# Gated fp8 cross product, layer norm and top-2 mixture-of-experts feed-forward

A Trainium2 kernel in raw Bass, and a series of changes to it. Each change is traced through the code, then its result is given.

For each of four batches the kernel centres and scales x, rounds x and the context to fp8 steps, multiplies them on the tensor engine and adds the gated product to x. A second normalisation gives `xn`, which feeds the router logits and, as two fp16 halves, the rows that the experts gather. Routing picks two experts per token, places tokens in 640 slots per expert, and a loop over eight experts gathers rows, runs both matmuls as three fp16 products and scatters the gated sums into `out`. Every engine runs its own program. Counting semaphores order them, including the reuse of the PSUM banks `mm1`, `mm2`, `marks_ps` and `xT_ps` and of the shared SBUF buffer `region`.

## The inputs

The reference program's inputs, by name, type and shape:

~~~text
x: float32 [4, 512, 512]
ctx_2048: float32 [4, 512, 512]
g_xattn: float32 [1]
g_ffn: float32 [1]
L0_ffn_Wg: float32 [512, 8]
L0_ffn_w1: float32 [8, 512, 2048]
L0_ffn_w2: float32 [8, 2048, 512]
~~~

## The kernel

This version passes the check below.

~~~python
from contextlib import ExitStack
import concourse.bass as bass
from concourse import mybir
F32 = mybir.dt.float32
F16 = mybir.dt.float16
I32 = mybir.dt.int32
ALU = mybir.AluOpType
ACT = mybir.ActivationFunctionType
X = mybir.AxisListType.X
P = 128
B, T, D = 4, 512, 512
E, F = 8, 2048
S = B * T
C = 640
MT = T // P
NT = S // P
KD = D // P
NF = F // P
NS = C // P
HALF = C // 2
EPS = 1e-5
FP8_MAX = 448.0
ACT_EPS, W_EPS = 1e-4, 1e-6
EXPONENT = 0x7F800000
TOP_MANTISSA = 0x00400000
SNAP = 2.0 ** 20
SNAP_MIN = 1.5 * 2.0 ** 14
W_TOP = 32.0
W_LEAST = 2.0 ** -100
GATE_SCALE = 2.0 ** 14
SKIP = 4096.0
def need(eng, sem, value):
    if not isinstance(value, int) or value > 0:
        eng.wait_ge(sem, value)
def alone(eng, sem):
    eng.sem_inc(sem, 1)
class Chain:
    def __init__(self, eng, sem, base, steps):
        self.eng, self.sem, self.base, self.steps, self.n = eng, sem, base, steps, 0
    def step(self, ins):
        ins.then_inc(self.sem, 1)
        self.n += 1
        self.eng.wait_ge(self.sem, self.base + self.n)
    def end(self):
        assert self.n == self.steps, (self.n, self.steps)
def build(nc, x, ctx_in, g_xattn, g_ffn, wg, w1, w2, out, xsplit):
    with ExitStack() as stack:
        def sb(name, shape, dt):
            return stack.enter_context(nc.sbuf_tensor(name, shape, dt))
        def ps(name, shape, dt):
            return stack.enter_context(nc.psum_tensor(name, shape, dt))
        def sem(name):
            return stack.enter_context(nc.semaphore(name))
        x_t = x.rearrange("b (m p) d -> p (b m) d", p=P)
        ctx_t = ctx_in.rearrange("b (m p) d -> b p m d", p=P)
        out_t = out.rearrange("b (m p) d -> b p m d", p=P)
        out_rows = out.rearrange("b t d -> (b t) d")
        xsplit_t = xsplit.rearrange("(b m p) c -> b p m c", p=P, m=MT)
        w1_t = w1.rearrange("e (k p) f -> e p k f", p=P)
        w2_t = w2.rearrange("e (f p) d -> e p f d", p=P)
        wg_t = wg.rearrange("(k p) e -> p k e", p=P)
        w1_stage = sb("w1_stage", [P, KD, F], F32)
        w2_stage = sb("w2_stage", [P, NF, D], F32)
        w1_split = sb("w1_split", [P, 2, KD, F], F16)
        KB = 256
        region = sb("region", [P, 102 * KB], F32)
        def cut(start_kib, kib, dt=F32):
            piece = region[:, start_kib * KB:(start_kib + kib) * KB]
            return piece if dt == F32 else piece.bitcast(dt)
        w2_split = cut(0, 32, F16).rearrange("p (h f d) -> p h f d", h=2, f=NF)
        hidden = cut(32, 40, F16).rearrange("p (h f c) -> p h f c", h=2, f=NF)
        xT = cut(72, 10, F16).rearrange("p (j c) -> p j c", j=2 * KD)
        x_slots = cut(82, 10, F16).rearrange("p (s c) -> p s c", s=NS)
        acc = cut(92, 10).rearrange("p (s d) -> p s d", s=NS)
        x_all = cut(0, 32).rearrange("p (i d) -> p i d", i=NT)
        xq = cut(32, 8)
        snap = cut(40, 8)
        cq = cut(48, 8)
        xqT = cut(56, 8).rearrange("p (k t) -> p k t", k=KD)
        cqT = cut(64, 8).rearrange("p (k t) -> p k t", k=KD)
        xn = cut(72, 8).rearrange("p (m d) -> p m d", m=MT)
        xn_split = cut(80, 8, F16).rearrange("p (m h d) -> p m h d", m=MT, h=2)
        xnT = cut(88, 8).rearrange("p (k t) -> p k t", k=KD)
        logits, prob, chosen, count_a, count_b, pos = (
            cut(96, 3)[:, j * NT * E:(j + 1) * NT * E].rearrange("p (i e) -> p i e", i=NT) for j in range(6))
        ident32 = cut(99, 1)[:, 0:P]
        ident16 = sb("ident16", [P, P], F16)
        before = sb("before", [P, P], F16)
        ones16 = sb("ones16", [P, P], F16)
        lower_e = sb("lower_e", [P, E, E], F32)
        slot_iota = sb("slot_iota", [P, C], F16)
        wg_sb = sb("wg_sb", [P, KD, E], F32)
        gains = sb("gains", [P, 2], F32)
        tanhs = sb("tanhs", [P, 2], F32)
        bn = sb("bn", [P, MT, 6], F32)
        mv = sb("mv", [P, MT, 2], F32)
        neg_mean = sb("neg_mean", [P, MT], F32)
        var_eps = sb("var_eps", [P, MT], F32)
        std = sb("std", [P, MT], F32)
        std2 = sb("std2", [P, MT], F32)
        rstd = sb("rstd", [P, MT], F32)
        bn2 = sb("bn2", [P, MT, 6], F32)
        mv2 = sb("mv2", [P, MT, 2], F32)
        shift = sb("shift", [P, MT], F32)
        var_eps2 = sb("var_eps2", [P, MT], F32)
        std_b = sb("std_b", [P, MT], F32)
        std2_b = sb("std2_b", [P, MT], F32)
        rstd_b = sb("rstd_b", [P, MT], F32)
        x_top = sb("x_top", [P, MT, KD], F32)
        x_safe = sb("x_safe", [P, MT, KD], F32)
        x_deq = sb("x_deq", [P, MT, KD], F32)
        x_up = sb("x_up", [P, MT, KD], F32)
        c_top = sb("c_top", [P, MT * KD], F32)
        c_all = sb("c_all", [P, MT * KD], F32)
        c_deq = sb("c_deq", [P, MT, KD], F32)
        c_up = sb("c_up", [P, MT * KD], F32)
        chosen16 = sb("chosen16", [P, NT, E], F16)
        row_a = sb("row_a", [P, NT], F32)
        slots = sb("slots", [P, E, NT], F32)
        marks = sb("marks", [P, E, NT, 3], F16)
        slot_now = sb("slot_now", [P, NT], F32)
        marks_now = sb("marks_now", [P, NT, 3], F16)
        onehot = sb("onehot", [P, 2, C], F16)
        found = sb("found", [P, NS, 3], F32)
        empty = sb("empty", [P, NS], F32)
        row_next = sb("row_next", [P, NS], I32)
        back_next = sb("back_next", [P, NS], I32)
        back_now = sb("back_now", [P, NS], I32)
        gate_next = sb("gate_next", [P, NS], F32)
        gate_now = sb("gate_now", [P, NS], F32)
        top1 = sb("top1", [P, NF], F32)
        top2 = sb("top2", [P, KD], F32)
        peak = sb("peak", [P, 2], F32)
        peak_all = sb("peak_all", [P, 2], F32)
        unit = sb("unit", [P, 2], F32)
        w_scale = sb("w_scale", [P, 2], F32)
        w_unscale = sb("w_unscale", [P, 2], F32)
        above = cut(32, 4).rearrange("p (i e f) -> p i e f", i=NT, e=E)
        equal = cut(36, 4).rearrange("p (i e f) -> p i e f", i=NT, e=E)
        mm1 = [ps(f"mm1_{i}", [P, 2, 512], F32) for i in range(2)]
        mm2 = [ps(f"mm2_{i}", [P, D], F32) for i in range(2)]
        marks_ps = ps("marks_ps", [P, 512], F32)
        xT_ps = ps("xT_ps", [P, 2 * KD, P], F16)
        turn = [mm1[k // 2][:, k % 2, :] for k in range(KD)]
        prod = [mm2[0][:, :], mm2[1][:, :], xT_ps[:, :, :].rearrange("p j t -> p (j t)").bitcast(F32), marks_ps[:, :]]
        xT_banks = [xT_ps, mm2[0][:, :].bitcast(F16).rearrange("p (j t) -> p j t", j=2 * KD)]
        logit_ps = marks_ps[:, 0:MT * E].rearrange("p (m e) -> p m e", m=MT)
        within_ps = marks_ps[:, 0:NT * E].rearrange("p (i e) -> p i e", i=NT)
        total_ps = mm1[0][:, 0, 0:NT * E].rearrange("p (i e) -> p i e", i=NT)
        found_ps = marks_ps[:, 0:NS * 3].rearrange("p (s c) -> p s c", s=NS)
        names = """x_first x_rest ctx_landed consts_in w1_in0 w1_in1 w1_in2 w1_in3 w2_in0 w2_in1
        w2_in2 w2_in3 rows_out split_out split_free const_base consts tanh_ready
        x_up_ready x_upped c_up_ready c_upped x_rounded ln1 var1 std1_ready centred ctop ctop_all xq_ready cq_ready xT_turned cT_turned xqT_ready
        cqT_ready prod_done prod_read ln2 var2 std2_ready norm_scale xn_ready xn_hi split_ready
        xnT_turned xnT_ready logits_done logits_read route exp_in exp_out chosen_ready counts_done
        pool_passed dve_passed picked onehot_ready found_done found_read idx_ready
        peak1_in peak1_out peak2_in peak2_out scale1_ready scale2_ready scaling
        peaked now_ready w1_hi w1_lo w2_hi w2_lo mm1_done hidden_hi hidden_done mm2_done combined
        turned_slots xT_ready""".split()
        q = {n: sem(n) for n in names}
        w1_in = [q[f"w1_in{k}"] for k in range(KD)]
        w2_in = [q[f"w2_in{k}"] for k in range(KD)]
        x_got = [sem(f"x_got{s}") for s in range(NS)]
        acc_got = [sem(f"acc_got{s}") for s in range(NS)]
        rows_back = [sem(f"rows_back{s}") for s in range(NS)]
        LN1_STEPS, LN1_HEAD, LN2_STEPS = 19, 2, 7
        FIND_STEPS, SCALE_STEPS = 3, 3
        WF = NF // KD
        block = stack.enter_context(nc.Block())
        @block.sync
        def _(sp):
            sp.dma_start(x_all[:, 0:MT, :], x_t[:, 0:MT, :]).then_inc(q["x_first"], 16)
            sp.dma_start(cq.rearrange("p (m d) -> p m d", m=MT), ctx_t[0]).then_inc(q["ctx_landed"], 16)
            sp.dma_start(x_all[:, MT:NT, :], x_t[:, MT:NT, :]).then_inc(q["x_rest"], 16)
            def load_w1(e, after):
                for k in range(KD):
                    if after is not None:
                        sp.wait_ge(q["w1_lo"], after + k + 1)
                    sp.dma_start(w1_stage[:, k, :], w1_t[e, :, k, :]).then_inc(w1_in[k], 16)
            def load_w2(e, after):
                for k in range(KD):
                    if after is not None:
                        sp.wait_ge(q["w2_lo"], after + WF * (k + 1))
                    sp.dma_start(w2_stage[:, WF * k:WF * (k + 1), :],
                                 w2_t[e, :, WF * k:WF * (k + 1), :]).then_inc(w2_in[k], 16)
            def load_context(b):
                sp.wait_ge(q["cT_turned"], b * KD)
                sp.dma_start(cq.rearrange("p (m d) -> p m d", m=MT), ctx_t[b]).then_inc(q["ctx_landed"], 16)
            def store(b):
                sp.wait_ge(q["split_ready"], b + 1)
                sp.dma_start(out_t[b], x_all[:, bass.ds(b * MT, MT), :]).then_inc(q["rows_out"], 16)
                sp.dma_start(xsplit_t[b], xn_split.rearrange("p m h d -> p m (h d)")).then_inc(q["split_out"], 16)
                sp.wait_ge(q["split_out"], 16 * b + 16)
                sp.sem_inc(q["split_free"], 1)
            load_w1(0, None)
            load_w2(0, None)
            sp.sem_inc(q["split_free"], 1)
            load_context(1)
            with nc.sync.Fori(1, B - 1) as b:
                load_context(b + 1)
                store(b - 1)
            store(B - 2)
            store(B - 1)
            with nc.sync.Fori(0, E - 1) as e:
                load_w1(e + 1, e * KD)
                load_w2(e + 1, e * NF)
        @block.gpsimd
        def _(pool):
            pool.dma_start(wg_sb[:, :, :], wg_t).then_inc(q["consts_in"], 16)
            pool.dma_start(gains[:, 0:1], g_xattn.unsqueeze(0).broadcast_to([P, 1])).then_inc(q["consts_in"], 16)
            pool.dma_start(gains[:, 1:2], g_ffn.unsqueeze(0).broadcast_to([P, 1])).then_inc(q["consts_in"], 16)
            for t, v in ((ident32, 0.0), (ident16, 0.0), (before, 0.0), (ones16, 1.0), (lower_e, 0.0)):
                last = nc.gpsimd.memset(t[:], v)
            last.then_inc(q["const_base"], 1)
            pool.wait_ge(q["const_base"], 1)
            for t in (ident32, ident16):
                nc.gpsimd.affine_select(out=t[:, :], in_=t[:, :], compare_op=ALU.not_equal, fill=1.0, base=0,
                                        pattern=[[-1, P]], channel_multiplier=1)
            nc.gpsimd.affine_select(out=before[:, :], in_=before[:, :], compare_op=ALU.is_ge, fill=1.0, base=0,
                                    pattern=[[-1, P]], channel_multiplier=1)
            nc.gpsimd.affine_select(out=lower_e[:, :, :], in_=lower_e[:, :, :], compare_op=ALU.is_ge, fill=1.0,
                                    base=0, pattern=[[-1, E], [1, E]], channel_multiplier=0)
            nc.gpsimd.iota(slot_iota[:, :], [[1, C]], base=0, channel_multiplier=0,
                           allow_small_or_imprecise_dtypes=True)
            nc.gpsimd.iota(marks[:, :, :, 0], [[0, E], [P, NT]], base=1, channel_multiplier=1,
                           allow_small_or_imprecise_dtypes=True).then_inc(q["consts"], 1)
            def context_peaks(b):
                pool.wait_ge(q["ctop"], b + 1)
                alone(pool, q["pool_passed"])
                nc.gpsimd.partition_all_reduce(c_all[:, :], c_top[:, :], P,
                                               bass.bass_isa.ReduceOp.max).then_inc(q["ctop_all"], 1)
            def low_rows(b):
                pool.wait_ge(q["xn_hi"], b + 1)
                alone(pool, q["pool_passed"])
                nc.gpsimd.tensor_tensor(xn_split[:, :, 1, :], xn[:, :, :], xn_split[:, :, 0, :],
                                        ALU.subtract).then_inc(q["split_ready"], 1)
            context_peaks(0)
            context_peaks(1)
            with nc.gpsimd.Fori(1, B - 1) as b:
                context_peaks(b + 1)
                low_rows(b - 1)
            def weight_peak(j, n):
                pool.wait_ge(q[f"peak{j + 1}_in"], n + 1)
                alone(pool, q["pool_passed"])
                nc.gpsimd.partition_all_reduce(peak_all[:, j:j + 1], peak[:, j:j + 1], P,
                                               bass.bass_isa.ReduceOp.max).then_inc(q[f"peak{j + 1}_out"], 1)
            def gather_x(n):
                pool.wait_ge(q["idx_ready"], n + 1)
                alone(pool, q["pool_passed"])
                for s in range(NS):
                    pool.indirect_dma_start(
                        x_slots[:, s, :], None, xsplit,
                        bass.IndirectOffsetOnAxis(ap=row_next[:, s:s + 1], axis=0)).then_inc(x_got[s], 16)
            def gather_acc():
                for s in range(NS):
                    pool.indirect_dma_start(
                        acc[:, s, :], None, out_rows,
                        bass.IndirectOffsetOnAxis(ap=row_next[:, s:s + 1], axis=0)).then_inc(acc_got[s], 16)
            def scatter(e, s):
                pool.wait_ge(q["combined"], e * NS + s + 2)
                alone(pool, q["pool_passed"])
                pool.indirect_dma_start(
                    out_rows, bass.IndirectOffsetOnAxis(ap=back_now[:, s:s + 1], axis=0), acc[:, s, :], None,
                    bounds_check=S - 1, oob_is_err=False).then_inc(rows_back[s], 16)
            low_rows(B - 2)
            weight_peak(0, 0)
            low_rows(B - 1)
            pool.wait_ge(q["rows_out"], 16 * B)
            pool.wait_ge(q["split_out"], 16 * B)
            gather_x(0)
            gather_acc()
            weight_peak(1, 0)
            with nc.gpsimd.Fori(0, E - 1) as e:
                weight_peak(0, e + 1)
                gather_x(e + 1)
                for s in range(NS - 1):
                    scatter(e, s)
                weight_peak(1, e + 1)
                scatter(e, NS - 1)
                for s in range(NS):
                    pool.wait_ge(rows_back[s], 16 * e + 16)
                    alone(pool, q["pool_passed"])
                gather_acc()
            for s in range(NS):
                scatter(E - 1, s)
            for s in range(NS):
                pool.wait_ge(rows_back[s], 16 * E)
        @block.tensor
        def _(pe):
            def turn_inputs(b):
                pe.wait_ge(q["cq_ready"], b + 1)
                for k in range(KD):
                    for m in range(MT):
                        mm = pe.transpose(turn[k][:, m * P:(m + 1) * P], cq[:, (m * KD + k) * P:(m * KD + k + 1) * P],
                                          ident32[:, :])
                    mm.then_inc(q["cT_turned"], 1)
                pe.wait_ge(q["xq_ready"], b + 1)
                for k in range(KD):
                    pe.wait_ge(q["cqT_ready"], b * KD + k + 1)
                    for m in range(MT):
                        mm = pe.transpose(turn[k][:, m * P:(m + 1) * P], xq[:, (m * KD + k) * P:(m * KD + k + 1) * P],
                                          ident32[:, :])
                    mm.then_inc(q["xT_turned"], 1)
                pe.wait_ge(q["xqT_ready"], b * KD + KD)
            def attend(b, logits):
                for m in range(MT):
                    need(pe, q["prod_read"], (b - 1) * MT + m + 1)
                    if m == MT - 1:
                        need(pe, q["logits_read"], logits)
                    for k in range(KD):
                        mm = pe.matmul(prod[m], xqT[:, k, m * P:(m + 1) * P], cqT[:, k, :],
                                       start=(k == 0), stop=(k == KD - 1))
                    mm.then_inc(q["prod_done"], 1)
            def router(b, logits=None):
                pe.wait_ge(q["xn_ready"], b + 1)
                for k in range(KD):
                    for m in range(MT):
                        mm = pe.transpose(turn[k][:, m * P:(m + 1) * P], xn[:, m, k * P:(k + 1) * P], ident32[:, :])
                    mm.then_inc(q["xnT_turned"], 1)
                pe.wait_ge(q["xnT_ready"], b * KD + KD)
                if logits is not None:
                    pe.wait_ge(q["logits_read"], logits)
                for m in range(MT):
                    for k in range(KD):
                        mm = pe.matmul(logit_ps[:, m, :], xnT[:, k, m * P:(m + 1) * P], wg_sb[:, k, :],
                                       start=(k == 0), stop=(k == KD - 1))
                mm.then_inc(q["logits_done"], 1)
            pe.wait_ge(q["consts"], 1)
            turn_inputs(0)
            attend(0, 0)
            pe.wait_ge(q["consts_in"], 48)
            with nc.tensor.Fori(1, B - 1) as b:
                turn_inputs(b)
                router(b - 1)
                attend(b, b)
            turn_inputs(B - 1)
            attend(B - 1, B - 2)
            pe.wait_ge(q["prod_read"], B * MT)
            router(B - 2)
            router(B - 1, B - 1)
            pe.wait_ge(q["chosen_ready"], 1)
            flat = chosen16[:, :, :].rearrange("p i e -> p (i e)")
            pe.matmul(marks_ps[:, 0:NT * E], before[:, :], flat, start=True, stop=True)
            pe.matmul(mm1[0][:, 0, 0:NT * E], ones16[:, :], flat, start=True, stop=True).then_inc(q["counts_done"], 1)
            def find(n, i):
                if i == 0:
                    pe.wait_ge(q["found_read"], n + 1)
                pe.wait_ge(q["onehot_ready"], n * NT + i + 1)
                for s in range(NS):
                    mm = pe.matmul(found_ps[:, s, :], onehot[:, i % 2, s * P:(s + 1) * P], marks_now[:, i, :],
                                   start=(i == 0 and s == 0), stop=(i == NT - 1), skip_group_check=True)
                mm.then_inc(q["found_done"], 1)
            def turn_slots(n, s, into=xT_ps, free=None):
                pe.wait_ge(x_got[s], 16 * n + 16)
                need(pe, q["xT_ready"], n * NS + s if free is None else free)
                for j in range(2 * KD):
                    mm = pe.transpose(into[:, j, :], x_slots[:, s, j * P:(j + 1) * P], ident16[:, :])
                mm.then_inc(q["turned_slots"], 1)
            for i in range(NT):
                find(0, i)
            for s in range(NS):
                turn_slots(0, s, xT_banks[s % 2], s - 1)
            def expert(e, last):
                pe.wait_ge(q["w1_lo"], e * KD + KD)
                pe.wait_ge(q["xT_ready"], e * NS + NS)
                for f in range(NF):
                    pe.wait_ge(q["hidden_done"], e * NF + f + 1)
                    cols = slice(f * P, (f + 1) * P)
                    for k in range(KD):
                        for wh, xh in ((0, 0), (0, 1), (1, 0)):
                            for c in range(2):
                                mm = pe.matmul(mm1[f % 2][:, c, 0:HALF], w1_split[:, wh, k, cols],
                                               xT[:, xh * KD + k, c * HALF:(c + 1) * HALF],
                                               start=(k == 0 and wh + xh == 0), stop=(k == KD - 1 and wh == 1))
                    mm.then_inc(q["mm1_done"], 1)
                    if not last:
                        find(e + 1, f)
                for s in range(NS):
                    if s != 1:
                        pe.wait_ge(q["combined"], e * NS + max(s, 1))
                    for f in range(NF):
                        if not last and f == NF // 2 and s < NS:
                            turn_slots(e + 1, s)
                        if s == 0:
                            pe.wait_ge(q["w2_lo"], e * NF + f + 1)
                            pe.wait_ge(q["hidden_done"], e * NF + f + 3)
                        for hh, wh in ((0, 0), (0, 1), (1, 0)):
                            mm = pe.matmul(mm2[s % 2][:, :], hidden[:, hh, f, s * P:(s + 1) * P], w2_split[:, wh, f, :],
                                           start=(f == 0 and hh + wh == 0), stop=(f == NF - 1 and hh == 1))
                    mm.then_inc(q["mm2_done"], 1)
            with nc.tensor.Fori(0, E - 1) as e:
                expert(e, False)
            expert(E - 1, True)
        @block.scalar
        def _(act):
            def x_tile(b, m):
                return x_all[:, bass.ds(b * MT + m, 1), :].rearrange("p o d -> p (o d)")
            def split_w1(n, k):
                act.wait_ge(q["scale1_ready"], n + 1)
                nc.scalar.activation(w1_split[:, 0, k, :], w1_stage[:, k, :], ACT.Copy,
                                     scale=w_scale[:, 0:1]).then_inc(q["w1_hi"], 1)
            def copy_turned(b, turned, done, dst):
                for k in range(KD):
                    act.wait_ge(turned, b * KD + k + 1)
                    nc.scalar.activation(dst[:, k, :], turn[k], ACT.Copy).then_inc(done, 1)
            def centre(b):
                act.wait_ge(q["var1"], b + 1)
                nc.scalar.activation(std[:, :], var_eps[:, :], ACT.Sqrt).then_inc(q["std1_ready"], 1)
                for m in range(MT):
                    last = nc.scalar.activation(xq[:, m * D:(m + 1) * D], x_tile(b, m), ACT.Identity,
                                                bias=neg_mean[:, m:m + 1])
                last.then_inc(q["centred"], 1)
            def normalise(b):
                act.wait_ge(q["var2"], b + 1)
                nc.scalar.activation(std_b[:, :], var_eps2[:, :], ACT.Sqrt).then_inc(q["std2_ready"], 1)
                act.wait_ge(q["norm_scale"], b + 1)
                act.wait_ge(q["split_free"], b + 1)
                for m in range(MT):
                    last = nc.scalar.activation(xn[:, m, :], x_tile(b, m), ACT.Identity, bias=shift[:, m:m + 1],
                                                scale=rstd_b[:, m:m + 1])
                last.then_inc(q["xn_ready"], 1)
                act.wait_ge(q["xn_ready"], b + 1)
                nc.scalar.activation(xn_split[:, :, 0, :], xn[:, :, :], ACT.Copy).then_inc(q["xn_hi"], 1)
            def keep_logits(b):
                act.wait_ge(q["logits_done"], b + 1)
                nc.scalar.activation(logits[:, bass.ds(b * MT, MT), :], logit_ps, ACT.Copy).then_inc(q["logits_read"], 1)
            def up(b):
                act.wait_ge(q["x_up_ready"], b + 1)
                for j in range(MT * KD):
                    last = nc.scalar.activation(xq[:, j * P:(j + 1) * P], xq[:, j * P:(j + 1) * P], ACT.Copy,
                                                scale=x_up[:, j // KD, j % KD:j % KD + 1])
                last.then_inc(q["x_upped"], 1)
            def context_up(b):
                act.wait_ge(q["c_up_ready"], b + 1)
                for j in range(MT * KD):
                    last = nc.scalar.activation(cq[:, j * P:(j + 1) * P], cq[:, j * P:(j + 1) * P], ACT.Copy,
                                                scale=c_up[:, j:j + 1])
                last.then_inc(q["c_upped"], 1)
            def down(b):
                act.wait_ge(q["x_rounded"], b + 1)
                for j in range(MT * KD):
                    last = nc.scalar.activation(xq[:, j * P:(j + 1) * P], xq[:, j * P:(j + 1) * P], ACT.Copy,
                                                scale=x_deq[:, j // KD, j % KD:j % KD + 1])
                last.then_inc(q["xq_ready"], 1)
                copy_turned(b, q["xT_turned"], q["xqT_ready"], xqT)
            centre(0)
            context_up(0)
            up(0)
            act.wait_ge(q["consts_in"], 48)
            nc.scalar.activation(tanhs[:, :], gains[:, :], ACT.Tanh).then_inc(q["tanh_ready"], 1)
            down(0)
            centre(1)
            context_up(1)
            with nc.scalar.Fori(1, B - 1) as b:
                up(b)
                down(b)
                normalise(b - 1)
                copy_turned(b - 1, q["xnT_turned"], q["xnT_ready"], xnT)
                centre(b + 1)
                context_up(b + 1)
                keep_logits(b - 1)
            up(B - 1)
            down(B - 1)
            normalise(B - 2)
            copy_turned(B - 2, q["xnT_turned"], q["xnT_ready"], xnT)
            normalise(B - 1)
            split_w1(0, 0)
            keep_logits(B - 2)
            copy_turned(B - 1, q["xnT_turned"], q["xnT_ready"], xnT)
            for k in range(1, KD):
                split_w1(0, k)
            keep_logits(B - 1)
            act.wait_ge(q["exp_in"], 1)
            nc.scalar.activation(prob[:, :, :], prob[:, :, :], ACT.Exp).then_inc(q["exp_out"], 1)
            def copy_slots(n, s, bank=xT_ps):
                act.wait_ge(q["turned_slots"], n * NS + s + 1)
                nc.scalar.activation(xT[:, :, s * P:(s + 1) * P], bank[:, :, :], ACT.Copy).then_inc(q["xT_ready"], 1)
            for s in range(NS):
                copy_slots(0, s, xT_banks[s % 2])
            def expert(e, last):
                for f in range(NF):
                    act.wait_ge(q["mm1_done"], e * NF + f + 1)
                    nc.scalar.activation(hidden[:, 0, f, :].rearrange("p (c h) -> p c h", c=2),
                                         mm1[f % 2][:, :, 0:HALF], ACT.Relu).then_inc(q["hidden_hi"], 1)
                    if f == 0:
                        act.wait_ge(q["scale2_ready"], e + 1)
                    nc.scalar.activation(w2_split[:, 0, f, :], w2_stage[:, f, :], ACT.Copy,
                                         scale=w_scale[:, 1:2]).then_inc(q["w2_hi"], 1)
                if not last:
                    for s in range(NS):
                        if s < KD:
                            split_w1(e + 1, s)
                        copy_slots(e + 1, s)
            with nc.scalar.Fori(0, E - 1) as e:
                expert(e, False)
            expert(E - 1, True)
        @block.vector
        def _(dve):
            V = nc.vector
            dve.sem_inc(q["hidden_done"], 2)
            dve.sem_inc(q["combined"], 1)
            dve.sem_inc(q["found_read"], 1)
            def x_tile(b, m):
                return x_all[:, bass.ds(b * MT + m, 1), :].rearrange("p o d -> p (o d)")
            def over(ap, n):
                return ap.unsqueeze(len(ap.shape)).broadcast_to(list(ap.shape) + [n])
            def blocks(ap):
                return ap.rearrange("p (j d) -> p j d", d=P)
            def round_fp8(ch, data, done=None):
                ch.step(V.tensor_scalar(snap.bitcast(I32), data.bitcast(I32), EXPONENT, TOP_MANTISSA,
                                        ALU.bitwise_and, ALU.bitwise_or))
                ch.step(V.tensor_scalar(snap, snap, SNAP, SNAP_MIN, ALU.mult, ALU.max))
                ch.step(V.tensor_tensor(data, data, snap, ALU.add))
                last = V.tensor_tensor(data, data, snap, ALU.subtract)
                if done is None:
                    ch.step(last)
                else:
                    last.then_inc(done, 1)
            def refine(ch, var, start, work, result):
                ch.step(V.reciprocal(work, start))
                ch.step(V.tensor_tensor(work, var, work, ALU.mult))
                ch.step(V.tensor_tensor(work, start, work, ALU.add))
                ch.step(V.reciprocal(work, work))
                ch.step(V.tensor_scalar(result, work, 2.0, None, ALU.mult))
            def statistics(b, landed):
                ch = Chain(dve, q["ln1"], b * LN1_STEPS, LN1_HEAD)
                dve.wait_ge(landed, 16)
                for m in range(MT):
                    last = V.bn_stats(bn[:, m, :], x_tile(b, m))
                ch.step(last)
                alone(dve, q["dve_passed"])
                for m in range(MT):
                    last = V.bn_aggr(mv[:, m, :], bn[:, m, :])
                ch.step(last)
                V.tensor_scalar(neg_mean[:, :], mv[:, :, 0], -1.0, None, ALU.mult)
                V.tensor_scalar(var_eps[:, :], mv[:, :, 1], EPS, None, ALU.add).then_inc(q["var1"], 1)
                dve.wait_ge(q["ctx_landed"], 16 * b + 16)
                V.tensor_reduce(c_top[:, :], blocks(cq), X, ALU.max, apply_absolute_value=True).then_inc(q["ctop"], 1)
                ch.end()
            def quantise(b):
                ch = Chain(dve, q["ln1"], b * LN1_STEPS + LN1_HEAD, LN1_STEPS - LN1_HEAD)
                dve.wait_ge(q["std1_ready"], b + 1)
                refine(ch, var_eps[:, :], std[:, :], std2[:, :], rstd[:, :])
                dve.wait_ge(q["ctop_all"], b + 1)
                ch.step(V.tensor_scalar(c_all[:, :], c_all[:, :], W_EPS, None, ALU.max))
                V.tensor_scalar(c_deq[:, :, :].rearrange("p m k -> p (m k)"), c_all[:, :], 1.0 / FP8_MAX, None, ALU.mult)
                ch.step(V.reciprocal(c_up[:, :], c_all[:, :]))
                V.tensor_scalar(c_up[:, :], c_up[:, :], FP8_MAX, None, ALU.mult).then_inc(q["c_up_ready"], 1)
                dve.wait_ge(q["centred"], b + 1)
                top = x_top[:, :, :]
                ch.step(V.tensor_reduce(top.rearrange("p m k -> p (m k)"), blocks(xq), X, ALU.max,
                                        apply_absolute_value=True))
                ch.step(V.tensor_tensor(top, top, over(rstd[:, :], KD), ALU.mult))
                ch.step(V.tensor_scalar(x_safe[:, :, :], top, ACT_EPS, None, ALU.max))
                V.tensor_scalar(x_deq[:, :, :], x_safe[:, :, :], 1.0 / FP8_MAX, None, ALU.mult)
                ch.step(V.reciprocal(x_up[:, :, :], x_safe[:, :, :]))
                V.scalar_tensor_tensor(x_up[:, :, :], x_up[:, :, :], FP8_MAX, over(rstd[:, :], KD),
                                       ALU.mult, ALU.mult).then_inc(q["x_up_ready"], 1)
                dve.wait_ge(q["c_upped"], b + 1)
                round_fp8(ch, cq, q["cq_ready"])
                dve.wait_ge(q["cq_ready"], b + 1)
                dve.wait_ge(q["x_upped"], b + 1)
                round_fp8(ch, xq, q["x_rounded"])
                ch.end()
            def scale_context(b):
                for k in range(KD):
                    dve.wait_ge(q["cT_turned"], b * KD + k + 1)
                    V.tensor_tensor(blocks(cqT[:, k, :]), blocks(turn[k]), over(c_deq[:, :, k], P),
                                    ALU.mult).then_inc(q["cqT_ready"], 1)
            def residual(b):
                ch = Chain(dve, q["ln2"], b * LN2_STEPS, LN2_STEPS)
                for m in range(MT):
                    dve.wait_ge(q["prod_done"], b * MT + m + 1)
                    V.scalar_tensor_tensor(x_tile(b, m), prod[m], tanhs[:, 0:1], x_tile(b, m),
                                           ALU.mult, ALU.add).then_inc(q["prod_read"], 1)
                dve.wait_ge(q["prod_read"], b * MT + MT)
                alone(dve, q["dve_passed"])
                for m in range(MT):
                    last = V.bn_stats(bn2[:, m, :], x_tile(b, m))
                ch.step(last)
                alone(dve, q["dve_passed"])
                for m in range(MT):
                    last = V.bn_aggr(mv2[:, m, :], bn2[:, m, :])
                ch.step(last)
                V.tensor_scalar(var_eps2[:, :], mv2[:, :, 1], EPS, None, ALU.add).then_inc(q["var2"], 1)
                dve.wait_ge(q["std2_ready"], b + 1)
                refine(ch, var_eps2[:, :], std_b[:, :], std2_b[:, :], rstd_b[:, :])
                V.scalar_tensor_tensor(shift[:, :], mv2[:, :, 0], -1.0, rstd_b[:, :], ALU.mult,
                                       ALU.mult).then_inc(q["norm_scale"], 1)
                ch.end()
            def w_peak(n, j):
                parts = (top1, top2)[j]
                V.tensor_reduce(peak[:, j:j + 1], parts[:, :], X, ALU.max).then_inc(q[f"peak{j + 1}_in"], 1)
            def w_scales(n, j, steps):
                ch = Chain(dve, q["scaling"], steps, SCALE_STEPS)
                dve.wait_ge(q[f"peak{j + 1}_out"], n + 1)
                u = unit[:, j:j + 1]
                ch.step(V.tensor_scalar(u, peak_all[:, j:j + 1], W_LEAST, None, ALU.max))
                ch.step(V.tensor_scalar(u.bitcast(I32), u.bitcast(I32), EXPONENT, None, ALU.bitwise_and))
                V.tensor_scalar(w_unscale[:, j:j + 1], u, 1.0 / W_TOP, None, ALU.mult)
                ch.step(V.reciprocal(w_scale[:, j:j + 1], u))
                V.tensor_scalar(w_scale[:, j:j + 1], w_scale[:, j:j + 1], W_TOP, None,
                                ALU.mult).then_inc(q[f"scale{j + 1}_ready"], 1)
                ch.end()
            def peak_w1(n, i):
                if i % (NF // KD) == 0:
                    dve.wait_ge(w1_in[i // (NF // KD)], 16 * n + 16)
                part = w1_stage[:, i // (NF // KD), :].rearrange("p (j f) -> p j f", j=NF // KD)[:, i % (NF // KD), :]
                return V.tensor_reduce(top1[:, i:i + 1], part, X, ALU.max, apply_absolute_value=True)
            def peak_w2(n, k):
                dve.wait_ge(w2_in[k], 16 * n + 16)
                return V.tensor_reduce(top2[:, k:k + 1], w2_stage[:, WF * k:WF * (k + 1), :].rearrange(
                    "p f d -> p (f d)"), X, ALU.max, apply_absolute_value=True)
            def low_w1(n, k):
                dve.wait_ge(q["w1_hi"], n * KD + k + 1)
                V.scalar_tensor_tensor(w1_split[:, 1, k, :], w1_stage[:, k, :], w_scale[:, 0:1], w1_split[:, 0, k, :],
                                       ALU.mult, ALU.subtract).then_inc(q["w1_lo"], 1)
            statistics(0, q["x_first"])
            quantise(0)
            scale_context(0)
            statistics(1, q["x_rest"])
            dve.wait_ge(q["tanh_ready"], 1)
            with nc.vector.Fori(1, B - 1) as b:
                quantise(b)
                scale_context(b)
                residual(b - 1)
                statistics(b + 1, q["x_rest"])
            quantise(B - 1)
            scale_context(B - 1)
            residual(B - 2)
            for i in range(NF):
                last = peak_w1(0, i)
            last.then_inc(q["picked"], 1)
            dve.wait_ge(q["picked"], 1)
            w_peak(0, 0)
            residual(B - 1)
            w_scales(0, 0, 0)
            for k in range(KD):
                low_w1(0, k)
            dve.wait_ge(q["logits_read"], B)
            ch = Chain(dve, q["route"], 0, None)
            ch.step(V.tensor_reduce(row_a[:, :], logits[:, :, :], X, ALU.max))
            V.tensor_tensor(prob[:, :, :], logits[:, :, :], over(row_a[:, :], E), ALU.subtract).then_inc(q["exp_in"], 1)
            mine = over(logits[:, :, :], E)
            other = logits[:, :, :].unsqueeze(2).broadcast_to([P, NT, E, E])
            ch.step(V.tensor_tensor(above, other, mine, ALU.is_gt))
            ch.step(V.tensor_tensor(equal, other, mine, ALU.is_equal))
            ch.step(V.tensor_tensor(equal, equal, lower_e[:, :, :].unsqueeze(1).broadcast_to([P, NT, E, E]), ALU.mult))
            ch.step(V.tensor_tensor(above, above, equal, ALU.add))
            ch.step(V.tensor_reduce(chosen[:, :, :], above, X, ALU.add))
            ch.step(V.tensor_scalar(chosen[:, :, :], chosen[:, :, :], 2.0, None, ALU.is_lt))
            V.tensor_copy(chosen16[:, :, :], chosen[:, :, :]).then_inc(q["chosen_ready"], 1)
            dve.wait_ge(q["exp_out"], 1)
            ch.step(V.tensor_reduce(row_a[:, :], prob[:, :, :], X, ALU.add))
            ch.step(V.reciprocal(row_a[:, :], row_a[:, :]))
            ch.step(V.tensor_tensor(prob[:, :, :], prob[:, :, :], over(row_a[:, :], E), ALU.mult))
            dve.wait_ge(q["counts_done"], 1)
            ch.step(V.tensor_copy(count_a[:, :, :], total_ps))
            src, dst = count_a, count_b
            step = 1
            while step < NT:
                V.tensor_copy(dst[:, 0:step, :], src[:, 0:step, :])
                ch.step(V.tensor_tensor(dst[:, step:NT, :], src[:, step:NT, :], src[:, 0:NT - step, :], ALU.add))
                src, dst, step = dst, src, 2 * step
            ch.step(V.tensor_tensor(src[:, :, :], src[:, :, :], total_ps, ALU.subtract))
            ch.step(V.tensor_tensor(pos[:, :, :], src[:, :, :], within_ps, ALU.add))
            ch.step(V.tensor_scalar(count_a[:, :, :], pos[:, :, :], float(C), None, ALU.is_lt))
            ch.step(V.tensor_tensor(chosen[:, :, :], chosen[:, :, :], count_a[:, :, :], ALU.mult))
            ch.step(V.scalar_tensor_tensor(pos[:, :, :], pos[:, :, :], 1.0, chosen[:, :, :], ALU.add, ALU.mult))
            V.tensor_scalar(slots[:, :, :].rearrange("p e i -> p i e"), pos[:, :, :], -1.0, None, ALU.add)
            ch.step(V.scalar_tensor_tensor(prob[:, :, :], prob[:, :, :], GATE_SCALE, chosen[:, :, :],
                                           ALU.mult, ALU.mult))
            dve.wait_ge(q["consts"], 1)
            high = marks[:, :, :, 1].rearrange("p e i -> p i e")
            ch.step(V.tensor_copy(high, prob[:, :, :]))
            ch.step(V.tensor_tensor(marks[:, :, :, 2].rearrange("p e i -> p i e"), prob[:, :, :], high, ALU.subtract))
            def pick(n, steps):
                V.tensor_copy(slot_now[:, :], slots[:, bass.ds(n, 1), :].rearrange("p o i -> p (o i)"))
                V.tensor_copy(marks_now[:, :, :].rearrange("p i c -> p (i c)"),
                              marks[:, bass.ds(n, 1), :, :].rearrange("p o i c -> p (o i c)")).then_inc(q["picked"], 1)
                dve.wait_ge(q["picked"], steps)
            def onehot_tile(n, i, free):
                if free is not None:
                    dve.wait_ge(q["found_done"], free)
                V.tensor_scalar(onehot[:, i % 2, :], slot_iota[:, :], slot_now[:, i:i + 1], None,
                                ALU.is_equal).then_inc(q["onehot_ready"], 1)
            def read_list(n):
                ch = Chain(dve, q["ln1"], B * LN1_STEPS + n * FIND_STEPS, FIND_STEPS)
                dve.wait_ge(q["found_done"], n * NT + NT)
                V.tensor_copy(found[:, :, :], found_ps).then_inc(q["found_read"], 1)
                dve.wait_ge(q["found_read"], n + 2)
                V.tensor_scalar(empty[:, :], found[:, :, 0], 0.0, SKIP, ALU.is_equal, ALU.mult)
                ch.step(V.tensor_scalar(row_next[:, :], found[:, :, 0], -1.0, 0.0, ALU.add, ALU.max))
                ch.step(V.tensor_tensor(gate_next[:, :], found[:, :, 1], found[:, :, 2], ALU.add))
                V.scalar_tensor_tensor(back_next[:, :], found[:, :, 0], -1.0, empty[:, :], ALU.add, ALU.add)
                ch.step(V.tensor_scalar(gate_next[:, :], gate_next[:, :], tanhs[:, 1:2], None, ALU.mult))
                V.tensor_scalar(gate_next[:, :], gate_next[:, :], 1.0 / GATE_SCALE, None,
                                ALU.mult).then_inc(q["idx_ready"], 1)
                ch.end()
            pick(0, 2)
            for i in range(NT):
                onehot_tile(0, i, i - 1 if i >= 2 else None)
            read_list(0)
            for k in range(KD):
                last = peak_w2(0, k)
            last.then_inc(q["picked"], 1)
            dve.wait_ge(q["picked"], 3)
            w_peak(0, 1)
            w_scales(0, 1, SCALE_STEPS)
            def expert(e, last):
                n = e + 1
                if not last:
                    pick(n, e + 4)
                for f in range(NF):
                    if not last:
                        onehot_tile(n, f, n * NT + f - 1)
                    dve.wait_ge(q["hidden_hi"], e * NF + f + 1)
                    V.scalar_tensor_tensor(hidden[:, 1, f, :].rearrange("p (c h) -> p c h", c=2),
                                           mm1[f % 2][:, :, 0:HALF], 0.0,
                                           hidden[:, 0, f, :].rearrange("p (c h) -> p c h", c=2),
                                           ALU.max, ALU.subtract).then_inc(q["hidden_done"], 1)
                    dve.wait_ge(q["w2_hi"], e * NF + f + 1)
                    V.scalar_tensor_tensor(w2_split[:, 1, f, :], w2_stage[:, f, :], w_scale[:, 1:2],
                                           w2_split[:, 0, f, :], ALU.mult, ALU.subtract).then_inc(q["w2_lo"], 1)
                    if not last:
                        ins = peak_w1(n, f)
                        if f == NF - 1:
                            ins.then_inc(q["peaked"], 1)
                            dve.wait_ge(q["peaked"], e * 2 + 1)
                            w_peak(n, 0)
                for s in range(NS):
                    dve.wait_ge(acc_got[s], 16 * e + 16)
                V.tensor_scalar(gate_now[:, :], gate_next[:, :], w_unscale[:, 0:1], w_unscale[:, 1:2],
                                ALU.mult, ALU.mult)
                V.tensor_copy(back_now[:, :], back_next[:, :]).then_inc(q["now_ready"], 1)
                dve.wait_ge(q["now_ready"], e + 1)
                if not last:
                    read_list(n)
                    w_scales(n, 0, (e + 1) * 2 * SCALE_STEPS)
                for s in range(NS):
                    if not last:
                        if s < KD:
                            low_w1(n, s)
                        if s > 0:
                            ins = peak_w2(n, s - 1)
                        if s == NS - 1:
                            ins.then_inc(q["peaked"], 1)
                            dve.wait_ge(q["peaked"], e * 2 + 2)
                            w_peak(n, 1)
                    dve.wait_ge(q["mm2_done"], e * NS + s + 1)
                    V.scalar_tensor_tensor(acc[:, s, :], mm2[s % 2][:, :], gate_now[:, s:s + 1], acc[:, s, :],
                                           ALU.mult, ALU.add).then_inc(q["combined"], 1)
                if not last:
                    w_scales(n, 1, (e + 1) * 2 * SCALE_STEPS + SCALE_STEPS)
            with nc.vector.Fori(0, E - 1) as e:
                expert(e, False)
            expert(E - 1, True)
_INS = ["x", "ctx_2048", "g_xattn", "g_ffn", "L0_ffn_Wg", "L0_ffn_w1", "L0_ffn_w2"]
def kernel(**inputs):
    import numpy as np
    import concourse.bacc as bacc
    from concourse.bass_utils import run_bass_kernel_spmd as run
    nc = bacc.Bacc("TRN2", target_bir_lowering=False, num_devices=1)
    arrays, args = {}, []
    for name in _INS:
        a = np.ascontiguousarray(inputs[name])
        arrays["in_" + name] = a
        args.append(nc.dram_tensor("in_" + name, a.shape, mybir.dt.from_np(a.dtype), kind="ExternalInput").ap())
    args.append(nc.dram_tensor("out_0", (B, T, D), F32, kind="ExternalOutput").ap())
    args.append(nc.dram_tensor("x_split", (S, 2 * D), F16, kind="Internal").ap())
    build(nc, *args)
    return run(nc, [arrays], core_ids=[0]).results[0]["out_0"]
~~~

## The check

Each version is built for the chip and then run in the instruction-level simulator with its race detector on. The run must end, and the outputs must be finite and agree with the reference within bounds. A version can fail by a data race (a PSUM bank conflict among them), a semaphore race, a deadlock, NaN or inf, wrong values, a read of memory that it has not written, or a refusal by the build. The simulator fills memory that was never written with NaN and refuses most reads of bytes that still belong to an earlier tile.

## Change 1, to the kernel above

~~~diff
--- before.py
+++ after.py
@@ -379,8 +379,8 @@
                     if s != 1:
                         pe.wait_ge(q["combined"], e * NS + max(s, 1))
                     for f in range(NF):
-                        if not last and f == NF // 2 and s < NS:
-                            turn_slots(e + 1, s)
+                        if not last and f % (NF // 2) == 0 and 3 <= 2 * s + f // (NF // 2) < 3 + NS:
+                            turn_slots(e + 1, 2 * s + f // (NF // 2) - 3)
                         if s == 0:
                             pe.wait_ge(q["w2_lo"], e * NF + f + 1)
                             pe.wait_ge(q["hidden_done"], e * NF + f + 3)
~~~

The change moves the five `turn_slots` calls for the next expert to half-tile steps, from the middle of slot tile 1 to the middle of slot tile 3. Two things are to be checked: whether the new condition calls `turn_slots` exactly once for every slot tile and in rising order, and whether each call's waits on `x_got` and `xT_ready` can be met without work that the tensor engine issues later.

`NF // 2` is 8, so only f = 0 and f = 8 pass the first test, and `2 * s + f // (NF // 2)` numbers the half-tiles 0 to 9. Half-tiles 3 to 7 pass the second test: (s, f) = (1, 8), (2, 0), (2, 8), (3, 0), (3, 8). Subtracting 3 gives slot tiles 0 to 4, each once and rising, which is the order in which `copy_slots` counts `turned_slots`.

`x_got` needs `gather_x(e + 1)`, hence `idx_ready` from `read_list(n)`. That needs the sixteen `find(e + 1, f)` calls of the first matmul phase, and the vector engine runs it before it waits on any `mm2_done` of this expert. For tile 0, `xT_ready` is already at `e * NS + NS`. Tile s needs the copy of tile s - 1, thus its earlier turn and `split_w1`, which waits on `scale1_ready`, also raised before this expert's `mm2_done` waits.

In the other direction, combining tile s for s = 1 to 3 needs `low_w1(n, s)`, so `split_w1(e + 1, s)`, queued behind `copy_slots(e + 1, s - 1)`. The tensor engine waits for combined tiles 1 and 2 at the starts of s = 3 and s = 4. The turns of tiles 0 and 1 are issued by (2, 0), so no circle closes.

Verdict: it passes the check.

Result: the version passed the check.

## Change 2, on top of change 1

~~~diff
--- before.py
+++ after.py
@@ -17,7 +17,9 @@
 KD = D // P
 NF = F // P
 NS = C // P
-HALF = C // 2
+WIDE = 512
+FULL = WIDE // P
+REST = C - WIDE
 EPS = 1e-5
 FP8_MAX = 448.0
 ACT_EPS, W_EPS = 1e-4, 1e-6
@@ -115,6 +117,7 @@
         c_deq = sb("c_deq", [P, MT, KD], F32)
         c_up = sb("c_up", [P, MT * KD], F32)
         chosen16 = sb("chosen16", [P, NT, E], F16)
+        loads = sb("loads", [P, E], I32)
         row_a = sb("row_a", [P, NT], F32)
         slots = sb("slots", [P, E, NT], F32)
         marks = sb("marks", [P, E, NT, 3], F16)
@@ -141,6 +144,8 @@
         mm2 = [ps(f"mm2_{i}", [P, D], F32) for i in range(2)]
         marks_ps = ps("marks_ps", [P, 512], F32)
         xT_ps = ps("xT_ps", [P, 2 * KD, P], F16)
+        def products(f):
+            return mm1[f % 2][:, :, :].rearrange("p c h -> p (c h)")[:, 0:C]
         turn = [mm1[k // 2][:, k % 2, :] for k in range(KD)]
         prod = [mm2[0][:, :], mm2[1][:, :], xT_ps[:, :, :].rearrange("p j t -> p (j t)").bitcast(F32), marks_ps[:, :]]
         xT_banks = [xT_ps, mm2[0][:, :].bitcast(F16).rearrange("p (j t) -> p j t", j=2 * KD)]
@@ -152,7 +157,7 @@
         w2_in2 w2_in3 rows_out split_out split_free const_base consts tanh_ready
         x_up_ready x_upped c_up_ready c_upped x_rounded ln1 var1 std1_ready centred ctop ctop_all xq_ready cq_ready xT_turned cT_turned xqT_ready
         cqT_ready prod_done prod_read ln2 var2 std2_ready norm_scale xn_ready xn_hi split_ready
-        xnT_turned xnT_ready logits_done logits_read route exp_in exp_out chosen_ready counts_done
+        xnT_turned xnT_ready logits_done logits_read route exp_in exp_out chosen_ready counts_done loads_ready
         pool_passed dve_passed picked onehot_ready found_done found_read idx_ready
         peak1_in peak1_out peak2_in peak2_out scale1_ready scale2_ready scaling
         peaked now_ready w1_hi w1_lo w2_hi w2_lo mm1_done hidden_hi hidden_done mm2_done combined
@@ -360,22 +365,23 @@
                 find(0, i)
             for s in range(NS):
                 turn_slots(0, s, xT_banks[s % 2], s - 1)
-            def expert(e, last):
+            def expert(e, last, rest):
                 pe.wait_ge(q["w1_lo"], e * KD + KD)
                 pe.wait_ge(q["xT_ready"], e * NS + NS)
+                blocks = [(0, WIDE)] + ([(WIDE, rest)] if rest else [])
                 for f in range(NF):
                     pe.wait_ge(q["hidden_done"], e * NF + f + 1)
                     cols = slice(f * P, (f + 1) * P)
                     for k in range(KD):
                         for wh, xh in ((0, 0), (0, 1), (1, 0)):
-                            for c in range(2):
-                                mm = pe.matmul(mm1[f % 2][:, c, 0:HALF], w1_split[:, wh, k, cols],
-                                               xT[:, xh * KD + k, c * HALF:(c + 1) * HALF],
+                            for start, size in blocks:
+                                mm = pe.matmul(products(f)[:, start:start + size], w1_split[:, wh, k, cols],
+                                               xT[:, xh * KD + k, start:start + size],
                                                start=(k == 0 and wh + xh == 0), stop=(k == KD - 1 and wh == 1))
                     mm.then_inc(q["mm1_done"], 1)
                     if not last:
                         find(e + 1, f)
-                for s in range(NS):
+                for s in range(NS if rest else FULL):
                     if s != 1:
                         pe.wait_ge(q["combined"], e * NS + max(s, 1))
                     for f in range(NF):
@@ -388,9 +394,21 @@
                             mm = pe.matmul(mm2[s % 2][:, :], hidden[:, hh, f, s * P:(s + 1) * P], w2_split[:, wh, f, :],
                                            start=(f == 0 and hh + wh == 0), stop=(f == NF - 1 and hh == 1))
                     mm.then_inc(q["mm2_done"], 1)
+                if not rest:
+                    pe.sem_inc(q["mm2_done"], 1)
+            def expert_by_load(e, last):
+                load = pe.value_load(loads[0:1, bass.ds(e, 1)], min_val=0, max_val=S)
+                with pe.If(load <= WIDE):
+                    expert(e, last, 0)
+                with pe.Else():
+                    with pe.If(load <= WIDE + REST // 2):
+                        expert(e, last, REST // 2)
+                    with pe.Else():
+                        expert(e, last, REST)
+            pe.wait_ge(q["loads_ready"], 1)
             with nc.tensor.Fori(0, E - 1) as e:
-                expert(e, False)
-            expert(E - 1, True)
+                expert_by_load(e, False)
+            expert_by_load(E - 1, True)
         @block.scalar
         def _(act):
             def x_tile(b, m):
@@ -480,8 +498,7 @@
             def expert(e, last):
                 for f in range(NF):
                     act.wait_ge(q["mm1_done"], e * NF + f + 1)
-                    nc.scalar.activation(hidden[:, 0, f, :].rearrange("p (c h) -> p c h", c=2),
-                                         mm1[f % 2][:, :, 0:HALF], ACT.Relu).then_inc(q["hidden_hi"], 1)
+                    nc.scalar.activation(hidden[:, 0, f, :], products(f), ACT.Relu).then_inc(q["hidden_hi"], 1)
                     if f == 0:
                         act.wait_ge(q["scale2_ready"], e + 1)
                     nc.scalar.activation(w2_split[:, 0, f, :], w2_stage[:, f, :], ACT.Copy,
@@ -662,6 +679,7 @@
                 V.tensor_copy(dst[:, 0:step, :], src[:, 0:step, :])
                 ch.step(V.tensor_tensor(dst[:, step:NT, :], src[:, step:NT, :], src[:, 0:NT - step, :], ALU.add))
                 src, dst, step = dst, src, 2 * step
+            V.tensor_copy(loads[:, :], src[:, NT - 1, :]).then_inc(q["loads_ready"], 1)
             ch.step(V.tensor_tensor(src[:, :, :], src[:, :, :], total_ps, ALU.subtract))
             ch.step(V.tensor_tensor(pos[:, :, :], src[:, :, :], within_ps, ALU.add))
             ch.step(V.tensor_scalar(count_a[:, :, :], pos[:, :, :], float(C), None, ALU.is_lt))
@@ -715,9 +733,7 @@
                     if not last:
                         onehot_tile(n, f, n * NT + f - 1)
                     dve.wait_ge(q["hidden_hi"], e * NF + f + 1)
-                    V.scalar_tensor_tensor(hidden[:, 1, f, :].rearrange("p (c h) -> p c h", c=2),
-                                           mm1[f % 2][:, :, 0:HALF], 0.0,
-                                           hidden[:, 0, f, :].rearrange("p (c h) -> p c h", c=2),
+                    V.scalar_tensor_tensor(hidden[:, 1, f, :], products(f), 0.0, hidden[:, 0, f, :],
                                            ALU.max, ALU.subtract).then_inc(q["hidden_done"], 1)
                     dve.wait_ge(q["w2_hi"], e * NF + f + 1)
                     V.scalar_tensor_tensor(w2_split[:, 1, f, :], w2_stage[:, f, :], w_scale[:, 1:2],
~~~

The change loads each expert's token count into the tensor engine and, by branch, computes 512, 576 or 640 slot columns. Two things are to be checked: whether columns of `products(f)` and `mm2[0]` that are read without being computed hold finite values that meet a zero gate, and whether `mm2_done`, with the added `sem_inc`, reaches slot tile 3's count only after that tile's matmuls complete.

With 512 or 576 columns computed, the rest of `products(f)` lies in the second bank, where transposes into `turn[1]` and `turn[3]` or earlier products left finite values. Each column is one slot, and slots past the load have zero marks, hence zero gates. `mm2[0]` at s = 4 holds tile 2's finite sums, also times zero. This place holds.

In the 512 branch `mm2_done` gets four increments from matmuls and one from `pe.sem_inc(q["mm2_done"], 1)`. The Trainium skill's page "PSUM — Partial Sum Buffer" says that a sequencer increment can fire while a matmul is in flight. Tile 3's count, `e * NS + 4`, can then come early, which would harm a chip.

Routing precedes every expert and breaks first. After four swaps `src` is `count_a`. `V.tensor_copy(loads[:, :], src[:, NT - 1, :])` reads its last eight values and raises only `loads_ready`, awaited by the tensor engine alone. The next line subtracts in place over all 128 values, and the last chain wait stands before the copy. Nothing on the vector engine orders this write after that read: a data race under the check's rule.

Verdict: it fails with a data race.

Result: the version failed with a data race.

~~~text
RaceCondition: Single-core race (core 0)
WRITE(region) without proper synchronization with prior op READ(region) which is DVE instruction #276, but this WRITE is only synchronized with DVE instructions through #275.
Prior Instruction I-6330 : DVE TensorCopy wait:S[route]>=15 out=[dt.int32@loads_set:[[8, 128], [1, 8]]] in=[dt.float32@region_set+25080:[[26112, 128], [1, 8]]]  update:S[loads_ready]++1
Current Instruction I-6331 : DVE TensorTensor out=[dt.float32@region_set+24960:[[26112, 128], [1, 128]]] in=[dt.float32@region_set+24960:[[26112, 128], [1, 128]], dt.float32@mm1_0_set:[[1024, 128], [1, 128]]] op=AluOpType.subtract  update:S[route]++1
~~~

## Change 3, to the kernel above

~~~diff
--- before.py
+++ after.py
@@ -337,7 +337,8 @@
             attend(B - 1, B - 2)
             pe.wait_ge(q["prod_read"], B * MT)
             router(B - 2)
-            router(B - 1, B - 1)
+            pe.wait_ge(q["logits_read"], B - 1)
+            router(B - 1)
             pe.wait_ge(q["chosen_ready"], 1)
             flat = chosen16[:, :, :].rearrange("p i e -> p (i e)")
             pe.matmul(marks_ps[:, 0:NT * E], before[:, :], flat, start=True, stop=True)
~~~

The change moves the wait for `logits_read` of `B - 1` from inside `router(B - 1)`, after its transposes, to the point before that call. Two things are to be checked: whether the scalar engine can reach and finish `keep_logits(B - 2)` without the transposes of `router(B - 1)`, and whether the matmuls of `router(B - 1)` still write `logit_ps` only after that read.

On the scalar engine `keep_logits(B - 2)` follows `copy_turned(B - 2, ...)`, `normalise(B - 1)` and `split_w1(0, 0)`. The first needs the transposes of `router(B - 2)`, issued before the new wait. `normalise(B - 1)` needs `var2` and `norm_scale` from `residual(B - 1)`, whose products come from `attend(B - 1, B - 2)`, and `split_free` at 4, reached through `store(B - 2)`. `split_w1(0, 0)` needs `scale1_ready`, which the vector engine raises after `residual(B - 1)`, with the peak reduced by `weight_peak(0, 0)`. `keep_logits(B - 2)` itself waits for `logits_done` at 3, raised by `router(B - 2)`. None of these needs a transpose of `router(B - 1)`. The first step that does, `copy_turned(B - 1, ...)`, is queued behind `keep_logits(B - 2)`, so no circle forms.

`logits_read` rises once per `keep_logits`, on the completion of its read, so the value `B - 1` = 3 means that batches 0, 1 and 2 have been read. The tensor engine passes `pe.wait_ge(q["logits_read"], B - 1)` before anything in `router(B - 1)` is issued. Its transposes write `turn`, in the `mm1` banks, and its matmuls into `logit_ps` come later still. The order of read and write is kept.

Verdict: it passes the check.

Result: the version passed the check.
